# A change to a kernel

A Trainium2 kernel in raw Bass. Each change is traced through the code before it is run; then its result is given, and at the end why.

## The inputs

From the reference program:

~~~python
kernel_name = 'mk_vit_tower_d2_tok_img1024_r4_b74220'
~~~

The reference program's inputs, by name, type and shape:

~~~text
x: float32 [16, 3, 96, 96]
L0_tok_W1: float32 [768, 256]
L0_tok_b1: float32 [256]
L0_tok_W2: float32 [256, 256]
L0_tok_b2: float32 [256]
L0_attn_qkv_w: float32 [256, 768]
L0_attn_qkv_b: float32 [768]
L0_attn_out_w: float32 [256, 256]
L0_attn_out_b: float32 [256]
L0_attn_w1: float32 [256, 1024]
L0_attn_b1: float32 [1024]
L0_attn_w2: float32 [1024, 256]
L0_attn_b2: float32 [256]
L0_attn_g1: float32 [256]
L0_attn_be1: float32 [256]
L0_attn_g2: float32 [256]
L0_attn_be2: float32 [256]
L0_ffn_shared_up: float32 [2, 128, 256]
L0_ffn_shared_down: float32 [2, 256, 128]
L0_ffn_routed_up: float32 [16, 128, 256]
L0_ffn_routed_down: float32 [16, 256, 128]
L0_ffn_router_w: float32 [16, 256]
L1_attn_Wq: float32 [256, 256]
L1_attn_bq: float32 [256]
L1_attn_Wk: float32 [256, 256]
L1_attn_bk: float32 [256]
L1_attn_Wv: float32 [256, 256]
L1_attn_bv: float32 [256]
L1_attn_Wo: float32 [256, 256]
L1_attn_bo: float32 [256]
L1_ffn_in_proj_w: float32 [4, 768, 256]
L1_ffn_in_proj_b: float32 [4, 768]
L1_ffn_out_proj_w: float32 [4, 256, 256]
L1_ffn_out_proj_b: float32 [4, 256]
L1_ffn_ln1_w: float32 [4, 256]
L1_ffn_ln1_b: float32 [4, 256]
L1_ffn_lin1_w: float32 [4, 1024, 256]
L1_ffn_lin1_b: float32 [4, 1024]
L1_ffn_lin2_w: float32 [4, 256, 1024]
L1_ffn_lin2_b: float32 [4, 256]
L1_ffn_ln2_w: float32 [4, 256]
L1_ffn_ln2_b: float32 [4, 256]
L1_ffn_gate_w: float32 [4, 256]
L1_ffn_gate_b: float32 [4]
~~~

## The kernel

This version passes the check below. Parts that the changes do not touch are left out, as marked.

~~~python
from collections import Counter
from contextlib import ExitStack
import numpy as np
import concourse.bass as bass
from concourse import mybir
F32 = mybir.dt.float32
F32R = mybir.dt.float32r
ALU = mybir.AluOpType
ACT = mybir.ActivationFunctionType
AX = mybir.AxisListType
P = 128
D = 256
C = D // P
IMAGES = 16
TOK = 36
HALVES = 2
HI = IMAGES // HALVES
NT = HI * TOK
HD = 16
HC = P // HD
PATCH = 768
KP = PATCH // P
FF = 1024
ROUTED, SHARED, TOPK = 16, 2, 4
EXPERTS, TOP2 = 4, 2
LN_EPS = 1e-5
ATTN_EPS = 1e-6
GROUPS = [(0, 3), (3, 3), (6, 2)]
SLOTS = 3
PITCH = SLOTS * TOK
MARGIN = (SLOTS - 1) * TOK
PADDED = MARGIN + HI * PITCH
TILE = 512
RING = 5
STAGES = 2
RT = 96
RB = NT // RT
UB = 4
WB = 4
HID = 8
def bias_columns():
    names = [("tok_b1", 2), ("tok_b2", 2), ("l0_qk_b", 4), ("l0_out_b", 2), ("l0_b1", 8), ("l0_b2", 2),
             ("g1", 2), ("be1", 2), ("g2", 2), ("be2", 2), ("l1_out_b", 2)]
    for e in range(EXPERTS):
        names += [(f"e{e}_qk_b", 4), (f"e{e}_out_b", 2), (f"e{e}_b1", 8), (f"e{e}_b2", 2),
                  (f"e{e}_g1", 2), (f"e{e}_be1", 2), (f"e{e}_g2", 2), (f"e{e}_be2", 2)]
    at, out = 0, {}
    for name, n in names:
        out[name] = (at, n)
        at += n
    return out, at
TOK_TILES = (PATCH + D) * D // (P * TILE)
ATT_ALONE = 4 * D * D // (P * TILE)
BLOCK_TILES = ATT_ALONE + 2 * D * FF // (P * TILE)
MOE_TILES = SHARED + ROUTED
ATT_TILES = [TOK_TILES] + [TOK_TILES + BLOCK_TILES + MOE_TILES + ATT_ALONE + e * BLOCK_TILES for e in range(EXPERTS)]
K_MEAN = 0
K_BLOCK = K_MEAN + P
K_DELTA = K_BLOCK + PITCH
K_IDENT = K_DELTA + TOK
K_FIRST = K_IDENT + P
K_EYE8 = K_FIRST + RB * ROUTED
K_ONES = K_EYE8 + HI
K_SHAPE = K_ONES + P
def shape_constants():
    k = np.zeros((P, K_SHAPE), np.float32)
    k[:, K_MEAN:K_MEAN + P] = 1.0 / D
    r = np.arange(PITCH)
    k[:PITCH, K_BLOCK:K_BLOCK + PITCH] = r[:, None] // TOK == r[None] // TOK
    k[:PITCH, K_DELTA:K_DELTA + TOK] = r[:, None] % TOK == np.arange(TOK)[None]
    k[:, K_IDENT:K_IDENT + P] = np.eye(P)
    k[:, K_FIRST:K_FIRST + RB * ROUTED] = np.arange(RB * ROUTED) % ROUTED != 0
    k[:HI, K_EYE8:K_EYE8 + HI] = np.eye(HI)
    k[:, K_ONES:K_ONES + P] = 1.0
    return k
def build_tower(nc, patches, weights, biases, vbias, hbias, router, gate, gate_b, constants, out, mixed):
    bcol, nbias = bias_columns()
    tiles = weights.shape[1] // TILE
    with ExitStack() as ctx:
        def sb(name, shape, dt=F32):
            return ctx.enter_context(nc.sbuf_tensor(name, shape, dt))
        def sem(name):
            return ctx.enter_context(nc.semaphore(name))
        u_ring = [ctx.enter_context(nc.psum_tensor(f"u_ring{i}", [P, TILE], F32)) for i in range(UB)]
        w_ring = [ctx.enter_context(nc.psum_tensor(f"w_ring{i}", [P, TILE], F32)) for i in range(WB)]
# ... lines 86 to 99 left out
        xr = sb("xr", [P, HALVES, C, NT])
# ... lines 101 to 132 left out
        with nc.sbuf_tensor("gb", [P, 2, NT], F32) as gb, \
                nc.sbuf_tensor("gth", [ROUTED, HALVES, NT], F32R) as gth, \
                nc.sbuf_tensor("gtl", [ROUTED, HALVES, NT], F32R) as gtl:
            pass
        qks = sb("qks", [P, C, 3, NT], F32R)
        with nc.sbuf_tensor("patch_raw", [P, HALVES, KP, NT], F32) as patch_raw, \
                nc.sbuf_tensor("patch_h", [P, HALVES, KP, NT], F32R) as patch_h, \
                nc.sbuf_tensor("patch_l", [P, HALVES, KP, NT], F32R) as patch_l:
            pass
        with nc.sbuf_tensor("head_products", [PITCH, 2, HD ** 3], F32) as head_products:
            pass
        qkx = sb("qkx", [P, HC, C, 3, NT], F32R)
        with nc.sbuf_tensor("av", [P, C, HC, NT], F32) as av:
# ... lines 146 to 156 left out
        patch_split = sem("patch_split")
        u_full, u_taken = sem("u_full"), sem("u_taken")
        d_full, d_taken = sem("d_full"), sem("d_taken")
        a_split = sem("a_split")
        norm_in = sem("norm_in")
# ... lines 162 to 188 left out
        flat = "p h c n -> p (h c n)"
        hb = xr[:].rearrange(flat)[:, 0:3 * D]
        hq = t2[0:PITCH].rearrange(flat)[:, 0:4 * D]
        hp = av[0:PITCH].rearrange("p c s n -> p (c s n)")[:, 0:HD ** 3]
        hv_p = head_products
        units = [(hv, g) for hv in range(HALVES) for g in range(len(GROUPS))]
        cube = [HD, HD, HD]
        SHARE = 6
        def value_products(u, heads):
            m, na = GROUPS[units[u][1]][1] * TOK, heads.stop - heads.start
            val = hq[0:m, D * (2 + u % 2):D * (3 + u % 2)].rearrange("p (b d) -> p d b", d=HD)
            shape = [m, na, HD, HD]
            return (hv_p[0:m, u % 2].rearrange("p (a d b) -> p a d b", a=HD, b=HD)[:, heads],
                    (h_s(u).rearrange("p (a b) -> p a b", b=HD)[:, heads].unsqueeze(2).to_broadcast(shape),
                     val.unsqueeze(1).to_broadcast(shape)))
        def h_s(u):
            return e_t[0:GROUPS[units[u][1]][1] * TOK, u % 2, 0:D]
        block = ctx.enter_context(nc.Block())
        def bc(name, i):
            return bias[:, bcol[name][0] + i:bcol[name][0] + i + 1]
        class Tally:
            def __init__(self, eng):
                self.eng, self.n = eng, Counter()
            def up(self, s, by=1):
                self.n[s.name] += by
                return s, by
            def more(self, s, by=1):
                self.n[s.name] += by
                self.eng.wait_ge(s, self.n[s.name])
            def own(self, s):
                self.eng.wait_ge(s, self.n[s.name])
            def room(self, s, used, size):
                if used >= size:
                    self.eng.wait_ge(s, used - size + 1)
        steps = [(hv, c, g) for hv in range(HALVES) for c in range(C) for g in range(len(GROUPS))]
        J, G = len(steps), len(GROUPS)
        ROUNDS = range(-2, J + 1)
        STAGE = {G - 3 + G * c: c for c in range(C)}
        PREPARE = {G - 2 + G * c: c for c in range(C)}
        N2_VAR = -1
        GATE_LOGITS = -2
        OUT_P = 2 * J // 3 + 1
        N1_VAR = OUT_P + 2
        FF_TILES = [("up", 0), ("up", 1), ("down", 0), ("up", 2), ("down", 1), ("down", 2), ("up", 3), ("down", 3)]
        LEAD, BETWEEN = 5, 3
        FF_REST = ([(1, i) for i in range(LEAD)]
                   + [(hv, i) for i in range(LEAD, len(FF_TILES)) for hv in range(HALVES)])
        FF_ORDER = [(0, i) for i in range(LEAD)] + FF_REST
        LATE = 2 * sum(way == "up" for way, _ in FF_TILES[BETWEEN:LEAD])
        made = [(hv, FF_TILES[i][1]) for hv, i in FF_ORDER if FF_TILES[i][0] == "up"]
        eaten = [(hv, FF_TILES[i][1]) for hv, i in FF_ORDER if FF_TILES[i][0] == "down"]
        aided = {blk: [i for i in range(ATT_TILES[blk] + ATT_ALONE + RING, ATT_TILES[blk] + BLOCK_TILES + RING - 1)
                       if i < tiles] for blk in range(1 + EXPERTS)}
        MOE_AHEAD, moe_tile = RING - 2, ATT_TILES[0] + BLOCK_TILES
        moe_aided = {e: moe_tile + e + MOE_AHEAD for e in range(1, MOE_TILES)}
        all_aided = list(range(STAGES)) + [i for blk in aided for i in aided[blk]] + list(moe_aided.values())
        EARLY = range(2, 1 + EXPERTS)
        def u_rounds(softmax, before, base):
            u, out = base + 2 * C, {}
            for j in ROUNDS:
                if 0 <= j + 1 < J:
                    u += 1
                    out["scores", steps[j + 1][:2]] = u
                u += softmax and 0 <= j < J
                if 0 <= j - 1 < J:
                    hv, c, g = steps[j - 1]
                    u += GROUPS[g][1]
                    out[hv, c] = u
                u += 2 * (j in STAGE) + HALVES * (before and j == N2_VAR) + (j == N1_VAR)
            return out, u + 2
        norm_u, ff_u = HALVES, HALVES * FF // P
        av_full = []
        banks_u = HALVES * C + 2 * norm_u
        for blk in range(1 + EXPERTS):
            products_at, banks_u = u_rounds(blk > 0, blk > 1, banks_u)
            av_full.append(products_at)
            banks_u += ff_u
            if blk == 0:
                banks_u += norm_u + HALVES * (SHARED + 2 * ROUTED) + 2 * norm_u
        @block.gpsimd
        def _(pool):
            def load(i):
                pool.dma_start(stage[:, i % STAGES], weights[:, TILE * i:TILE * (i + 1)]
                               ).then_inc(stage_dma[i % STAGES], 16)
            t = Tally(pool)
            def expand_v(c):
                for s in range(SLOTS):
                    r = slice(TOK * s, TOK * (s + 1))
                    g = sum(ni > s for _, ni in GROUPS)
                    to, come = (ap[:, 0:g].bitcast(F32).rearrange("p g (l d) -> p (g l) d", l=2)[:, :, P * c:P * (c + 1)]
                                for ap in (vm[r, s], vs[r]))
                    pool.dma_start(to, come).then_inc(v_dma[c], 16)
# ... lines 281 to 286 left out
            for i in range(tiles):
                if i == ATT_TILES[0] + 3:
                    pool.wait_ge(u_full, HALVES * C)
                    nc.gpsimd.memset(qkx[:].bitcast(F32), 0.0).then_inc(zeroed, 1)
                if i == ATT_TILES[1] - ATT_ALONE + RING:
# ... lines 292 to 304 left out
                if i in first_tile:
                    blk, part = first_tile[i]
                    if part == 0:
# ... lines 308 to 310 left out
                        t.more(v_split)
                        pool.wait_ge(u_taken, av_full[blk][0, 0])
                        expand_v(0)
                    else:
                        pool.wait_ge(u_taken, av_full[blk][0, 1])
                        expand_v(1)
                raw = stage[:, i % STAGES]
# ... lines 318 to 325 left out
                nc.gpsimd.tensor_tensor(wl[:, i % RING], raw, wh[:, i % RING].bitcast(F32),
                                        ALU.subtract).then_inc(w_ready, 1 + (i in all_aided))
                if i + STAGES < tiles and i + STAGES not in all_aided:
                    pool.wait_ge(w_ready, 2 * (i + 1))
                    load(i + STAGES)
        @block.sync
        def _(sp):
# ... lines 333 to 341 left out
            for n in range(1 + EXPERTS):
# ... lines 343 to 357 left out
                def extract(blk, hv, c):
                    sp.wait_ge(u_taken, av_full[blk][hv, c])
                    for s in range(HC):
                        r = slice(HD * s, HD * (s + 1))
                        sp.dma_start(t1[r, hv, c], av[r, c, s]).then_inc(av_dma[hv][c], 16)
                if n == 1:
                    sp.wait_ge(zeroed, 4)
                def expand(c, scored=None):
                    t.more(qk_split)
                    if scored:
                        sp.wait_ge(u_taken, scored)
                    for s in range(HC):
                        r = slice(HD * s, HD * (s + 1))
                        sp.dma_start(qkx[r, s, c].bitcast(F32), qks[r, c].bitcast(F32)).then_inc(qk_dma[c], 16)
# ... lines 372 to 393 left out
        def _(pe):
            t = Tally(pe)
            n = Counter()
            def u_bank():
                t.room(u_taken, n["u"], UB)
                n["u"] += 1
                return u_ring[(n["u"] - 1) % UB]
            def d_bank():
                t.room(d_taken, n["d"], WB)
                n["d"] += 1
                return w_ring[(n["d"] - 1) % WB]
            def product(o, lhs, rhs, start, stop):
                first = nc.tensor.matmul(o, lhs[0], rhs[0], start=start, stop=False)
                second = nc.tensor.matmul(o, lhs[0], rhs[1], start=False, stop=False)
                if n["tiles_done"]:
                    first.then_inc(w_used, n["tiles_done"])
                    n["tiles_done"] = 0
                if n["hid_done"]:
                    second.then_inc(hid_used, n["hid_done"])
                    n["hid_done"] = 0
                return nc.tensor.matmul(o, lhs[1], rhs[0], start=False, stop=stop)
            def tile(i):
                pe.wait_ge(w_ready, 2 * (n["tile"] + i + 1))
                return (n["tile"] + i) % RING
            def done(k):
                n["tile"] += k
                n["tiles_done"] += k
            def w(s, col, width=P):
                return wh[:, s, col:col + width], wl[:, s, col:col + width]
            def a(hv, k, cols=slice(0, NT)):
                return ah[:, hv, k, cols], al[:, hv, k, cols]
            def feature_mean(o, src, full):
                for k in range(C):
                    last = nc.tensor.matmul(o[:, 0:NT], kshape[:, K_MEAN:K_MEAN + P], src[:, k],
                                            start=(k == 0), stop=(k == C - 1))
                last.then_inc(full, 1)
            def mean(src, hv, added=None):
                if added:
                    pe.wait_ge(d_taken, added)
                else:
                    t.more(norm_in)
                feature_mean(d_bank(), src[:, hv], d_full)
            def variance(hv):
                t.more(squared)
                feature_mean(u_bank(), t2[:, hv], u_full)
            def norms(src, residual):
                ends = [n["d"] - C * (HALVES - 1 - hv) if residual else None for hv in range(HALVES)]
                for hv in range(HALVES):
                    mean(src, hv, ends[hv])
                for hv in range(HALVES):
                    variance(hv)
            def linear2(hv, s, bank, full):
                for m in range(2):
                    o = bank()[:, 0:NT]
                    for k in range(C):
                        last = product(o, w(s, P * (2 * m + k)), a(hv, k), k == 0, k == C - 1)
                    last.then_inc(full, 1)
                return last
            def prepare(hv, c, with_v=True, with_qk=True, ahead=0):
                if with_qk:
                    if c == 0:
                        t.more(a_split)
                    for i in range(2):
                        s, o = tile(ahead + i), u_bank()[:, 0:NT]
                        for k in range(C):
                            last = product(o, w(s, P * (C * c + k)), a(hv, k), k == 0, k == C - 1)
                        last.then_inc(u_full, 1)
                if c == 0 and with_v:
                    s = tile(2)
                    for i0, ni in GROUPS:
                        o = d_bank()[0:ni * TOK, 0:D]
                        for k in range(C):
                            last = product(o, a(hv, k, slice(TOK * i0, TOK * (i0 + ni))),
                                           w(s, D * k, D), k == 0, k == C - 1)
                        last.then_inc(d_full, 1)
            def image_logits():
                t.more(xm_ready)
                for hv in range(HALVES):
                    o = d_bank()[0:HI, 0:EXPERTS]
                    for k in range(C):
                        last = nc.tensor.matmul(o, xm[:, hv, k], gt[:, EXPERTS * k:EXPERTS * (k + 1)],
                                                start=(k == 0), stop=(k == C - 1))
                    last.then_inc(d_full, 1)
            def spread_gates():
                t.more(wx_ready)
                for hv in range(HALVES):
                    nc.tensor.matmul(d_bank()[:, 0:EXPERTS * HI], kshape[0:HI, K_ONES:K_ONES + P],
                                     wx[:, hv].rearrange("i e j -> i (e j)"), start=True, stop=True).then_inc(d_full, 1)
            def attention(blk):
                softmax, before = blk > 0, blk > 1
                first, xr_before = n["tile"], n["d"]
                scores = {}
                def out_proj(hv):
                    t.more(a_split)
                    n["tile"] = first + 3
                    linear2(hv, tile(0), d_bank, d_full)
                    n["tile"] = first
                    return n["d"]
                def images(step):
                    hv, c, g = step
                    i0, ni = GROUPS[g]
                    for i in range(ni):
                        at = PITCH * (i0 + i) + MARGIN - TOK * i
                        yield (slice(at, at + ni * TOK), slice(TOK * (i0 + i), TOK * (i0 + i + 1)),
                               i == 0, i == ni - 1)
                for c in range(C):
                    prepare(0, c, with_qk=c > 0 or blk not in EARLY)
                if before:
                    for hv in range(HALVES):
                        mean(xr, hv, xr_before - C * (HALVES - 1 - hv))
                for j in ROUNDS:
                    if j + 2 < J:
                        hv, c, g = steps[j + 2]
                        r = slice(0, GROUPS[g][1] * TOK)
                        if g == 0 and softmax:
                            t.more(pads_ready)
                            t.more(qk_dma[c], 16 * HC)
                        if softmax:
                            o = d_bank()[r, 0:HC * TOK]
                            for padded, own, start, stop in images(steps[j + 2]):
                                last = nc.tensor.matmul(o, qpad[:, c, padded], qkx[:, :, c, 2, own], start=start, stop=stop)
                            last.then_inc(d_full, 1)
                    if 0 <= j + 1 < J:
                        hv, c, g = steps[j + 1]
                        r = slice(0, GROUPS[g][1] * TOK)
                        if g == 0 and not softmax:
                            t.more(pads_ready)
                            t.more(qk_dma[c], 16 * HC)
                        o = u_bank()[r, 0:HC * TOK]
                        for padded, own, start, stop in images(steps[j + 1]):
                            last = product(o, (kpad[:, 0, c, padded], kpad[:, 1, c, padded]),
                                           (qkx[:, :, c, 0, own], qkx[:, :, c, 1, own]), start, stop and not softmax)
                        if softmax:
                            t.more(mx_ready)
                            last = nc.tensor.matmul(o, block_w[r, r], mx[r, (j + 1) % 2], start=False, stop=True)
                        last.then_inc(u_full, 1)
                        scores[j + 1] = n["u"]
                    if 0 <= j < J:
                        r = slice(0, GROUPS[steps[j][2]][1] * TOK)
                        pe.wait_ge(u_taken, scores[j])
                        o = (u_bank() if softmax else d_bank())[r, 0:HC * TOK]
                        nc.tensor.matmul(o, kshape[r, K_BLOCK:K_BLOCK + r.stop], e_t[r, j % 2], start=True, stop=True
                                         ).then_inc(u_full if softmax else d_full, 1)
                    if 0 <= j - 1 < J:
                        hv, c, g = steps[j - 1]
# ... lines 539 to 543 left out
                        for i in range(ni):
                            o = u_bank()[:, 0:HC * TOK]
                            product(o, (vm[r, i, g, P * c:P * (c + 1)], vm[r, i, g, D + P * c:D + P * (c + 1)]),
                                    (eh[r, (j - 1) % 3], el[r, (j - 1) % 3]), True, True
                                    ).then_inc(u_full, 1)
                    if j in STAGE:
                        prepare(1, STAGE[j], with_v=False)
                    if j in PREPARE:
                        prepare(1, PREPARE[j], with_qk=False)
                        if PREPARE[j] == C - 1:
                            n["tiles_done"] += 3
                    if before and j == N2_VAR:
                        for hv in range(HALVES):
                            variance(hv)
                    if blk == 1 and j == GATE_LOGITS:
                        image_logits()
                    if blk == 1 and j == GATE_LOGITS + 2:
                        spread_gates()
                    if j == OUT_P:
                        residual = out_proj(0)
                    if j == OUT_P + 1:
                        mean(xr, 0, residual)
                    if j == N1_VAR:
                        variance(0)
# ... lines 568 to 577 left out
                ff(0, 2)
                pe.wait_ge(d_taken, residual)
                feature_mean(u_bank(), xr[:, 1], u_full)
                if LEAD > BETWEEN:
                    ff(0, BETWEEN)
# ... lines 583 to 587 left out
                for hv, i in FF_REST:
                    if (hv, i) == (0, len(FF_TILES) - 1) and blk + 1 in EARLY:
                        prepare(0, 0, with_v=False, ahead=len(FF_TILES))
                    ff(hv, i)
                end()
            def feed_forward():
                acc, before = {}, t.n[hid_ready.name]
                slots = {pair: 2 * k for k, pair in enumerate(made)}
                def fold(hv):
                    acc[hv] = [d_bank() for _ in range(C)]
                def tile_products(hv, i):
                    way, p = FF_TILES[i]
                    s = tile(i)
                    if way == "up":
                        linear2(hv, s, u_bank, u_full)
                    else:
                        for b in range(2):
                            block = slots[hv, p] + b
                            pe.wait_ge(hid_ready, before + block + 1)
                            for m in range(C):
                                last = product(acc[hv][m][:, 0:NT], w(s, P * (2 * b + m)),
                                               (hid[:, block % HID, 0], hid[:, block % HID, 1]),
                                               p == 0 and b == 0, p == len(FF_TILES) // 2 - 1 and b == 1)
                                if p == len(FF_TILES) // 2 - 1 and b == 1:
                                    last.then_inc(d_full, 1)
# ... lines 613 to 615 left out
                def end():
                    n["tile"] += len(FF_TILES)
                    n["hid"] += 2 * len(made)
                    t.up(hid_ready, 2 * len(made))
                return tile_products, fold, end
            def back(u):
                if u >= 0:
                    m = GROUPS[units[u][1]][1] * TOK
                    t.more(back_dma[u % 2], 16)
                    for c in range(C):
                        nc.tensor.transpose(d_bank()[:, 0:m], rs[0:m, u % 2, P * c:P * (c + 1)],
                                            kshape[0:m, K_IDENT:K_IDENT + m]).then_inc(d_full, 1)
            for hv in range(HALVES):
                t.more(patch_split)
                for m in range(C):
                    o = u_bank()[:, 0:NT]
                    for k in range(KP):
                        b = KP * m + k
                        s = tile(b // 4)
                        last = product(o, w(s, P * (b % 4)), (patch_h[:, hv, k], patch_l[:, hv, k]),
                                       k == 0, k == KP - 1)
                    last.then_inc(u_full, 1)
            done(3)
            s = tile(0)
            pe.wait_ge(k_ready, 1)
            for hv in range(HALVES):
                t.more(a_split)
# ... lines 643 to 667 left out
            E = SHARED + ROUTED
            for e in range(E + 1):
                if e < E:
                    s = tile(1 if e else 0)
                    for hv in range(HALVES):
                        o = u_bank()[:, 0:NT]
                        for k in range(C):
                            last = product(o, w(s, P * k), a(hv, k), k == 0, k == C - 1)
                        last.then_inc(u_full, 1)
                        if e >= SHARED:
                            if e == SHARED and hv == 0:
                                pe.wait_ge(d_taken, gates)
                            r = e - SHARED
                            o = u_bank()[:, 0:NT]
                            pick = eye_w[:, r:r + 1].to_broadcast([ROUTED, P])
                            nc.tensor.matmul(o, pick, gth[:, hv], start=True, stop=False)
                            nc.tensor.matmul(o, pick, gtl[:, hv], start=False, stop=True
                                             ).then_inc(u_full, 1)
                if e:
                    s = tile(0)
# ... lines 688 to 697 left out
                    done(1)
            norms(h, True)
            t.more(a_split, HALVES)
            for u in range(len(units) + 3):
# ... lines 702 to 717 left out
            done(1)
            norms(h, True)
            for e in range(EXPERTS):
                attention(1 + e)
            norms(xr, True)
        @block.scalar
        def _(act):
            t = Tally(act)
            n = Counter()
            def bank():
                t.more(u_full)
                n["u"] += 1
                return u_ring[(n["u"] - 1) % UB]
            def rsqrt(hv):
                o = bank()[:, 0:NT]
                nc.scalar.activation(rstd[:, hv], o, ACT.Ln, bias=eps_t[:, 0:1]).then_inc(*t.up(u_taken))
                t.own(u_taken)
                nc.scalar.activation(rstd[:, hv], rstd[:, hv], ACT.Exp, scale=-0.5).then_inc(*t.up(r_ready))
            def squares(hv, mean_taken=d_taken, _one=1):
                t.more(dve_in)
                for c, s in enumerate((mean_taken, squared)):
                    nc.scalar.activation(t2[:, hv, c], t1[:, hv, c], ACT.Square).then_inc(s, 1)
            def affine(hv, g, b):
                t.more(dve_in)
                for c in range(C):
                    last = nc.scalar.activation(ah[:, hv, c], t2[:, hv, c], ACT.Identity,
                                                scale=bc(g, c), bias=bc(b, c))
                last.then_inc(*t.up(act_out))
            def norms(g=None, b=None):
                for hv in range(HALVES):
                    squares(hv)
                for hv in range(HALVES):
                    rsqrt(hv)
                if g:
                    for hv in range(HALVES):
                        affine(hv, g, b)
            def round_tile(i):
                t.more(aid_dma[i % STAGES], 16)
                if i >= RING:
                    act.wait_ge(w_used, i - RING + 1)
                nc.scalar.activation(wh[:, i % RING], stage[:, i % STAGES], ACT.Copy).then_inc(w_high, 1)
            def attention(blk, qk_bias, norm1, before, f, b1):
                softmax = blk > 0
                def prepare(hv, c, qk_bias=qk_bias):
                    for i, dst in ((0, t1), (1, t2)):
                        o = bank()[:, 0:NT]
                        nc.scalar.activation(dst[:, hv, c], o, ACT.Identity, bias=bc(qk_bias, 2 * i + c)
                                             ).then_inc(*t.up(u_taken))
                    if not softmax:
                        for _m in range(2):
                            t.more(dve_in)
                            nc.scalar.activation(xr[:, hv, c], xr[:, hv, c], ACT.Exp).then_inc(*t.up(act_out))
                for c in range(C):
                    if c or blk not in EARLY:
                        prepare(0, c)
                if blk in EARLY:
                    round_tile(aided[blk - 1][-1])
                for j in ROUNDS:
                    if j == N1_VAR:
                        squares(0)
                    if 0 <= j + 1 < J:
                        r = slice(0, GROUPS[steps[j + 1][2]][1] * TOK)
                        o = bank()[r, 0:HC * TOK]
                        t.room(ps_ready, n["e"], 2)
                        n["e"] += 1
                        score_f, sc = (ACT.Exp, HD ** -0.5) if softmax else (ACT.Identity, 1.0)
                        nc.scalar.activation(e_t[r, (j + 1) % 2], o, score_f, scale=sc).then_inc(*t.up(u_taken))
                    if softmax and 0 <= j < J:
                        r = slice(0, GROUPS[steps[j][2]][1] * TOK)
                        o = bank()[r, 0:HC * TOK]
                        nc.scalar.activation(rs[r, j % 2], o, ACT.Ln).then_inc(*t.up(u_taken))
                        t.own(u_taken)
                        nc.scalar.activation(rs[r, j % 2], rs[r, j % 2], ACT.Exp, scale=-1.0
                                             ).then_inc(*t.up(r_ready))
                    if 0 <= j - 1 < J:
                        hv, c, g = steps[j - 1]
                        i0, ni = GROUPS[g]
                        if g == 0:
                            if n["av", c]:
                                act.wait_ge(av_dma[1 - hv][c], 16 * HC * ((n["av", c] + 1) // 2))
                            n["av", c] += 1
                        for i in range(ni):
                            o = bank()[:, 0:HC * TOK].rearrange("p (s q) -> p s q", q=TOK)
                            at = TOK * (i0 + i)
                            nc.scalar.activation(av[:, c, :, at:at + TOK], o, ACT.Copy
                                                 ).then_inc(*t.up(u_taken))
                    if before and j == N2_VAR - 1:
                        for hv in range(HALVES):
                            squares(hv)
                    if blk == 1 and j == GATE_LOGITS + 1:
                        for hv in range(HALVES):
                            t.more(dve_in)
                            nc.scalar.activation(ge[:, hv], gl[:, hv], ACT.Exp).then_inc(*t.up(act_out))
                    if j in STAGE:
                        prepare(1, STAGE[j])
                    if before and j == N2_VAR:
                        for hv in range(HALVES):
                            rsqrt(hv)
                    if j == N1_VAR:
                        rsqrt(0)
                affine(0, *norm1)
                todo = [bc(b1, 2 * p + m) for _, p in made for m in range(2)]
                def hiddens(k):
                    for _ in range(k):
                        hidden(f, todo.pop(0))
                hiddens(4)
                n["u"] += 1
                t.up(u_full)
                squares(1, *t.up(u_taken))
                hiddens(LATE)
                if not softmax:
                    nc.scalar.preload_act_table_set("natural_log_exp_and_others")
                rsqrt(1)
                affine(1, *norm1)
                high = [i for i in aided[blk]]
                for blocks_first, free in ((4, 1), (2, 2), (2, 1), (2, 1)):
                    hiddens(blocks_first)
                    for i in high[:free]:
                        round_tile(i)
                    high = high[free:]
                if blk + 1 in EARLY:
                    prepare(0, 0, f"e{blk}_qk_b")
                for i in high[:-1] if blk + 1 in EARLY else high:
                    round_tile(i)
            def hidden(f, b):
                o = bank()[:, 0:NT]
                t.room(hid_ready, n["hf"], 2)
                nc.scalar.activation(hf[:, n["hf"] % 2], o, f, **({"bias": b} if b is not None else {})
                                     ).then_inc(*t.up(u_taken))
                n["hf"] += 1
            for i in range(STAGES):
                round_tile(i)
            act.wait_ge(k_ready, 1)
            for hv in range(HALVES):
                for m in range(C):
                    o = bank()[:, 0:NT]
                    nc.scalar.activation(t1[:, hv, m], o, ACT.Silu, bias=bc("tok_b1", m)).then_inc(*t.up(u_taken))
            nc.scalar.preload_act_table_set("natural_log_exp_and_others")
            norms()
            norms("g1", "be1")
            attention(0, "l0_qk_b", ("g2", "be2"), False, ACT.Gelu, "l0_b1")
            nc.scalar.preload_act_table_set("natural_log_exp_and_others")
            norms()
# ... lines 861 to 863 left out
            for e in range(SHARED + ROUTED):
                for hv in range(HALVES):
                    hidden(ACT.Gelu, None)
                    if e >= SHARED:
                        o = bank()[:, 0:NT]
                        nc.scalar.activation(gb[:, n["gb"] % 2], o, ACT.Copy).then_inc(*t.up(u_taken))
                        n["gb"] += 1
                if e in moe_aided:
# ... lines 872 to 882 left out
        def _(dve):
# ... lines 884 to 886 left out
            def step(ins):
                ins.then_inc(*t.up(dve_step))
                t.own(dve_step)
            def tell(ins, s):
                ins.then_inc(*t.up(s))
                t.own(s)
            def banks(k=1):
                n["u"] += k
            def taken():
                n["u"] += 1
                dve.wait_ge(u_taken, n["u"])
            def bank():
                t.more(d_full)
                n["d"] += 1
                return w_ring[(n["d"] - 1) % WB]
            def take(ins):
                ins.then_inc(*t.up(d_taken))
                t.own(d_taken)
            def split(src, hv):
                step(v.tensor_copy(ah[:, hv], src))
                tell(v.tensor_tensor(al[:, hv], src, ah[:, hv].bitcast(F32), ALU.subtract), a_split)
            def affine(dst, hv, g, b):
                for c in range(C):
                    step(v.tensor_scalar(dst[:, hv, c], t2[:, hv, c], bc(g, c), bc(b, c), ALU.mult, ALU.add))
            def low(src, hv, g, b):
                affine(src, hv, g, b)
                t.more(act_out)
                tell(v.tensor_tensor(al[:, hv], src[:, hv], ah[:, hv].bitcast(F32), ALU.subtract), a_split)
            def center(src, hv, from_u=False):
                if from_u:
                    n["u"] += 1
                    dve.wait_ge(u_full, n["u"])
                    o = u_ring[(n["u"] - 1) % UB][:, 0:NT]
                else:
                    o = bank()[:, 0:NT]
                    t.up(d_taken)
                tell(v.tensor_tensor(t1[:, hv], src[:, hv], o.unsqueeze(1).to_broadcast([P, C, NT]), ALU.subtract),
                     dve_in)
            def normal(dst, hv, s=None):
                t.more(r_ready)
                ins = v.tensor_tensor(dst[:, hv], t1[:, hv], rstd[:, hv].unsqueeze(1).to_broadcast([P, C, NT]), ALU.mult)
                if s is not None:
                    tell(ins, s)
                else:
                    step(ins)
            def norms(src, dst, g=None, b=None, last=False, then=None):
                for hv in range(HALVES):
                    center(src, hv)
                banks(HALVES)
                for hv in range(HALVES):
                    normal(t2 if g else dst, hv, then if last or not g else dve_in)
                if g:
                    for hv in range(HALVES):
                        (affine if last else low)(dst, hv, g, b)
            def residual(dst, src, b, halves=range(HALVES)):
                for hv in halves:
                    for c in range(C):
                        o = bank()[:, 0:NT]
                        if b:
                            take(v.scalar_tensor_tensor(dst[:, hv, c], o, bc(b, c), src[:, hv, c], ALU.add, ALU.add))
                        else:
                            take(v.tensor_tensor(dst[:, hv, c], o, src[:, hv, c], ALU.add))
            def gated(e, hv):
                for c in range(C):
                    step(v.tensor_tensor(by_image(rstd[:])[:, c], by_image(xr[:, hv])[:, c],
                                         wimg[:, hv, e].unsqueeze(2).to_broadcast([P, HI, TOK]), ALU.mult))
                last = v.tensor_tensor(h[:, hv], h[:, hv], rstd[:], ALU.add)
                if e == EXPERTS - 1:
                    tell(last, out_ready)
                else:
                    step(last)
            def images(ap):
                return ap[:, :, MARGIN:PADDED].rearrange("p c (i w) -> p c i w", w=PITCH)[:, :, :, 0:TOK]
            def by_image(ap):
                return ap.rearrange("p c (i q) -> p c i q", q=TOK)
            def image_gates(stage):
                for hv in range(HALVES):
                    if stage == 0:
                        step(v.tensor_reduce(xm[:, hv], by_image(x[:, hv]), AX.X, ALU.add))
                        ins = v.tensor_scalar(xm[:, hv], xm[:, hv], 1.0 / TOK, None, ALU.mult)
                        if hv:
                            tell(ins, xm_ready)
                        else:
                            step(ins)
                    if stage == 1:
                        step(v.memset(lg1[:, hv], -3e38))
                        take(v.tensor_tensor(lg1[:, hv, 0:EXPERTS], bank()[0:HI, 0:EXPERTS], gtb[0:HI], ALU.add))
                        step(v.max(top1[:, hv], lg1[:, hv]))
                        tell(v.tensor_scalar(gl[:, hv], lg1[:, hv, 0:EXPERTS], top1[:, hv, 0:1], None, ALU.subtract),
                             dve_in)
                    if stage == 2:
                        t.more(act_out)
                        ex, total = ge[:, hv], sel_n[0:HI, 0:1]
                        step(v.tensor_reduce(total, ex, AX.X, ALU.add))
                        step(v.reciprocal(total, total))
                        step(v.tensor_scalar(ex, ex, total, None, ALU.mult))
                        keep = select(lg1[:, hv, 0:EXPERTS], top1[:, hv:hv + 1, TOP2 - 1:TOP2],
                                      kshape[0:HI, K_FIRST:K_FIRST + EXPERTS], TOP2, HI, 1, EXPERTS,
                                      sm[0:HI, 0:2 * EXPERTS].rearrange("p (a n) -> p a n", a=2))
                        step(v.tensor_tensor(keep, keep, ex, ALU.mult))
                        ins = v.tensor_tensor(wx[:, hv], keep.unsqueeze(2).to_broadcast([HI, EXPERTS, HI]),
                                              kshape[0:HI, K_EYE8:K_EYE8 + HI].unsqueeze(1)
                                              .to_broadcast([HI, EXPERTS, HI]), ALU.mult)
                        if hv:
                            tell(ins, wx_ready)
                        else:
                            step(ins)
                    if stage == 3:
                        o = bank()[:, 0:EXPERTS * HI].rearrange("p (e i) -> p e i", i=HI)
                        take(v.tensor_copy(wimg[:, hv], o))
            def attention(softmax, src, blk, res, out_b, norm_dst, norm1):
                before = blk > 1
                def prepare(hv, c, with_v=True, with_qk=True):
                    if with_qk:
                        stage_qk(hv, c)
                        pad_qk(hv, c)
                    if with_v and c == 0:
                        prepare_v(hv)
                def stage_qk(hv, c):
                    banks(2)
                    dve.wait_ge(u_taken, n["u"])
                    q, k, ex = t1[:, hv, c], t2[:, hv, c], xr[:, hv, c]
                    if not softmax:
                        for m in (q, k):
                            tell(v.tensor_scalar(ex, m, 0.0, None, ALU.min), dve_in)
# ... lines 1012 to 1015 left out
                    n["att", c] += 1
                    step(v.tensor_copy(qks[:, c, 0], q))
                    step(v.tensor_copy(qks[:, c, 2], k))
                    tell(v.tensor_tensor(qks[:, c, 1], q, qks[:, c, 0].bitcast(F32), ALU.subtract), qk_split)
                def pad_qk(hv, c):
                    q, k = t1[:, hv, c], t2[:, hv, c]
                    row = lambda ap: ap.rearrange("p (i q) -> p i q", q=TOK)
                    v.tensor_copy(images(kpad[:, 0])[:, c], row(k))
                    ins = v.tensor_tensor(images(kpad[:, 1])[:, c], row(k), row(qks[:, c, 2].bitcast(F32)), ALU.subtract)
                    if softmax:
                        ins = v.tensor_copy(images(qpad)[:, c], row(q))
                    tell(ins, pads_ready)
                def prepare_v(hv):
                    dve.wait_ge(vb_dma, 16 * (blk + 1))
                    for d in range(C):
                        if n["vs"]:
                            dve.wait_ge(v_dma[d], 16 * SLOTS * n["vs"])
                    n["vs"] += 1
                    for g, (i0, ni) in enumerate(GROUPS):
                        r = slice(0, ni * TOK)
                        o = bank()[r, 0:D]
                        take(v.tensor_tensor(vf[r], o, vb[r, blk % 2], ALU.add))
                        step(v.tensor_copy(vs[r, g, 0:D], vf[r]))
                        last = v.tensor_tensor(vs[r, g, D:2 * D], vf[r], vs[r, g, 0:D].bitcast(F32), ALU.subtract)
                        if g < len(GROUPS) - 1:
                            step(last)
                    tell(last, v_split)
                def own_products(hv):
                    for c in range(C):
                        t.more(av_dma[hv][c], 16 * HC)
                    split(t1[:, hv], hv)
                if softmax and blk not in EARLY:
                    split(src[:, 0], 0)
                for c in range(C):
                    prepare(0, c, with_qk=c > 0 or blk not in EARLY)
                for j in ROUNDS:
                    if blk == 1 and 0 <= j - GATE_LOGITS < 4:
                        image_gates(j - GATE_LOGITS)
                    if before and j == N2_VAR - 1:
                        for hv in range(HALVES):
                            center(xr, hv)
                    if before and j == N2_VAR + 1:
                        for hv in range(HALVES):
                            normal(t2, hv)
                            affine(xr, hv, f"e{blk - 2}_g2", f"e{blk - 2}_be2")
                    if before and j == N2_VAR + 2:
                        for hv in range(HALVES):
                            gated(blk - 2, hv)
                    if j == OUT_P:
                        own_products(0)
                    if j == OUT_P + 1:
                        residual(xr, res, out_b, [0])
                    if j == N1_VAR:
                        center(xr, 0)
                    if j == N1_VAR + 1:
                        normal(t2, 0, dve_in)
                    if softmax and j + 2 < J:
                        m = GROUPS[steps[j + 2][2]][1] * TOK
                        lim = shift[0:m, j % 2]
                        o = bank()[0:m, 0:HC * TOK].rearrange("p (s k) -> p s k", k=TOK)
                        v.tensor_reduce(lim, o, AX.X, ALU.max, negate=True).then_inc(*t.up(d_taken))
                    banks(0 <= j + 1 < J)
                    scores_u = n["u"]
                    if 0 <= j < J:
                        r = slice(0, GROUPS[steps[j][2]][1] * TOK)
                        i = j % 2
                        if softmax:
                            banks()
                            t.more(r_ready)
                        else:
                            o = bank()[r, 0:HC * TOK]
                            take(v.tensor_scalar(rs[r, i], o, ATTN_EPS, None, ALU.max))
                            step(v.reciprocal(rs[r, i], rs[r, i]))
                        v.tensor_tensor(e_t[r, i], e_t[r, i], rs[r, i], ALU.mult).then_inc(*t.up(dve_step))
                    if softmax and j + 2 < J:
                        t.own(d_taken)
                        v.tensor_tensor(mx[0:m, j % 2],
                                        kshape[0:m, K_DELTA:K_DELTA + TOK].unsqueeze(1).to_broadcast([m, HC, TOK]),
# ... lines 1094 to 1101 left out
                    if j in STAGE:
                        if softmax and STAGE[j] == 0:
                            split(src[:, 1], 1)
                        stage_qk(1, STAGE[j])
                    if j in PREPARE:
                        dve.wait_ge(u_taken, scores_u)
                        pad_qk(1, PREPARE[j])
                        prepare(1, PREPARE[j], with_qk=False)
                    if before and j == N2_VAR:
                        banks(HALVES)
                    if j == N1_VAR:
# ... lines 1113 to 1115 left out
                def hiddens(k):
                    for _ in range(k):
                        b = next(blocks)
                        used = first - 1 if b < HID else first + 2 * eaten.index(made[(b - HID) // 2]) + b % 2
                        hidden(False, b % HID, used)
                dve.wait_ge(av_dma[1][0], t.n[av_dma[1][0].name] + 16 * HC)
                hiddens(4)
                own_products(1)
                residual(xr, res, out_b, [1])
                center(xr, 1, from_u=True)
                hiddens(LATE)
                banks()
                normal(t2, 1, dve_in)
                low(norm_dst, 1, *norm1)
                hiddens(2 * len(made) - 6 - LATE)
                if blk + 1 in EARLY:
                    split(src[:, 0], 0)
                hiddens(2)
                if blk + 1 in EARLY:
                    prepare(0, 0, with_v=False)
            def hidden(by_gate, slot=None, used=None):
                taken()
# ... lines 1138 to 1200 left out
            def heads_back(u):
                if u >= 0:
                    hv, g = units[u]
                    i0, ni = GROUPS[g]
                    for c in range(C):
                        take(v.tensor_copy(t1[:, hv, c, TOK * i0:TOK * (i0 + ni)], bank()[:, 0:ni * TOK]))
            def split_patches(hv):
                dve.wait_ge(patch_dma[hv], 16)
                step(v.tensor_copy(patch_h[:, hv], patch_raw[:, hv]))
                tell(v.tensor_tensor(patch_l[:, hv], patch_raw[:, hv], patch_h[:, hv].bitcast(F32), ALU.subtract),
                     patch_split)
# ... lines 1212 to 1220 left out
            for hv in range(HALVES):
                banks(C)
                dve.wait_ge(u_taken, n["u"])
                split(t1[:, hv], hv)
            for hv in range(HALVES):
# ... lines 1226 to 1284 left out
def blocks(w, order):
    k, m = w.shape[0] // P, w.shape[1] // P
    b = w.reshape(k, P, m, P)
    return b.transpose((1, 2, 0, 3) if order == "mk" else (1, 0, 2, 3)).reshape(P, -1)
def expert_pairs(w1, w2):
    a, b = blocks(w1, "mk"), blocks(w2, "km")
    order = [(a, 0), (a, 1), (b, 0), (a, 2), (b, 1), (b, 2), (a, 3), (b, 3)]
    return [m[:, TILE * p:TILE * (p + 1)] for m, p in order]
def attention_weights(wq, wk, wv, wo):
    return [blocks(wq, "mk"), blocks(wk, "mk"), blocks(wv, "km"), blocks(wo, "mk")]
def kernel(**inputs):
# ... lines 1296 to 1306 left out
    for up, down in zip(ups, downs):
# ... lines 1308 to 1340 left out
    args = [nc.dram_tensor(k, v.shape, mybir.dt.from_np(v.dtype), kind="ExternalInput").ap()
            for k, v in arrays.items()]
    out = nc.dram_tensor("out", (HALVES, P, C, NT), F32, kind="ExternalOutput").ap()
    mixed = nc.dram_tensor("mixed", (IMAGES, HD, TOK, HD), F32, kind="Internal").ap()
# ... lines 1345 to 1348 left out
def blocks_narrow(w):
    return w.reshape(C, P, -1).transpose(1, 0, 2).reshape(P, -1)
~~~

## The check

Each version is built for the chip and then run in the instruction-level simulator with its race detector on. The run must end, and the outputs must be finite and agree with the reference within bounds. A version can fail by a data race, a semaphore race, a deadlock, NaN or inf, wrong values, a read of memory that it has not written, or a refusal by the build. The simulator fills memory that was never written with NaN and refuses most reads of bytes that still belong to an earlier tile.

## Change 1, to the kernel above

~~~diff
--- before.py
+++ after.py
@@ -225,7 +225,7 @@
         ROUNDS = range(-2, J + 1)
         STAGE = {G - 3 + G * c: c for c in range(C)}
         PREPARE = {G - 2 + G * c: c for c in range(C)}
-        N2_VAR = -1
+        N2_VAR = -2
         GATE_LOGITS = -2
         OUT_P = 2 * J // 3 + 1
         N1_VAR = OUT_P + 2
@@ -496,11 +496,14 @@
                         at = PITCH * (i0 + i) + MARGIN - TOK * i
                         yield (slice(at, at + ni * TOK), slice(TOK * (i0 + i), TOK * (i0 + i + 1)),
                                i == 0, i == ni - 1)
-                for c in range(C):
-                    prepare(0, c, with_qk=c > 0 or blk not in EARLY)
+                if blk not in EARLY:
+                    prepare(0, 0)
+                prepare(0, 1)
                 if before:
                     for hv in range(HALVES):
                         mean(xr, hv, xr_before - C * (HALVES - 1 - hv))
+                if blk in EARLY:
+                    prepare(0, 0, with_qk=False)
                 for j in ROUNDS:
                     if j + 2 < J:
                         hv, c, g = steps[j + 2]
@@ -770,6 +773,9 @@
                 for c in range(C):
                     if c or blk not in EARLY:
                         prepare(0, c)
+                if before:
+                    for hv in range(HALVES):
+                        squares(hv)
                 if blk in EARLY:
                     round_tile(aided[blk - 1][-1])
                 for j in ROUNDS:
@@ -801,9 +807,6 @@
                             at = TOK * (i0 + i)
                             nc.scalar.activation(av[:, c, :, at:at + TOK], o, ACT.Copy
                                                  ).then_inc(*t.up(u_taken))
-                    if before and j == N2_VAR - 1:
-                        for hv in range(HALVES):
-                            squares(hv)
                     if blk == 1 and j == GATE_LOGITS + 1:
                         for hv in range(HALVES):
                             t.more(dve_in)
@@ -1046,14 +1049,17 @@
                     split(t1[:, hv], hv)
                 if softmax and blk not in EARLY:
                     split(src[:, 0], 0)
-                for c in range(C):
-                    prepare(0, c, with_qk=c > 0 or blk not in EARLY)
+                if blk not in EARLY:
+                    prepare(0, 0)
+                prepare(0, 1)
+                if before:
+                    for hv in range(HALVES):
+                        center(xr, hv)
+                if blk in EARLY:
+                    prepare(0, 0, with_qk=False)
                 for j in ROUNDS:
                     if blk == 1 and 0 <= j - GATE_LOGITS < 4:
                         image_gates(j - GATE_LOGITS)
-                    if before and j == N2_VAR - 1:
-                        for hv in range(HALVES):
-                            center(xr, hv)
                     if before and j == N2_VAR + 1:
                         for hv in range(HALVES):
                             normal(t2, hv)
~~~

### Trace

1. Hunks in order.
 - `N2_VAR` goes from -1 to -2. This shifts the u-bank count in `u_rounds`, PE `variance`, ACT `rsqrt`, DVE `banks(HALVES)`, `normal`/`affine` and `gated`.
 - PE: for blk 2..4 the two xr means now come before the V products. This concerns `w_ring`, `d_full` and `d_taken`.
 - ACT: `squares` now precede `round_tile(aided[blk-1][-1])`. This touches t1, t2, `dve_in`, `d_taken` and `squared`.
 - ACT: the old `squares` at round `N2_VAR - 1` are removed.
 - DVE: `prepare(0, 1)`, then both `center`, then V. The old `center` inside round -2 is removed.

2. `EARLY = range(2, 1 + EXPERTS)` is {2,3,4}, and `before` is blk > 1, so both hold for the same blocks. For blk 0 and 1, PE and DVE run `prepare(0,0)` and `prepare(0,1)` as before; in `prepare`, V belongs to c == 0 only. Those blocks are unchanged.

3. u-bank count. `ROUNDS = range(-2, 13)`. At j=-2 no step has j+1 >= 0, so PE only calls `variance` twice, ACT calls `rsqrt` twice, and DVE adds `banks(2)`. At j=-1 all three count the step 0 scores. `u_rounds` adds HALVES at j=-2, before `out["scores", ...]` of step 0, which matches PE order. The counts agree, so `scored` and `av_full` follow.

4. d-bank order. Let X be `xr_before`. PE now allocates mean0 = X, mean1 = X+1, V0..V2 = X+2..X+4, max0 = X+5. DVE consumes center0, center1, three V banks, then the j=-2 reduce. The pairing by `w_ring[(n["d"] - 1) % WB]` is the same on both sides.

5. Could `center` overwrite q or k in t1 and t2? On DVE, `pad_qk(0,1)` is the last reader of t1[:,0,1] and t2[:,0,1] and ends in `tell(ins, pads_ready)`, which waits. c=0 was padded at the end of the previous feed-forward. `center` writes t1 after that, and `squares` write t2 after `t.more(dve_in)`. Closed.

6. Are t2, rstd and xr safe one round earlier? `variance` waits `t.more(squared)`. `normal` at j=-1 waits `r_ready`, which follows the PE read of t2. `affine` rewrites xr after both means reached `d_full`, which the centers awaited. `gated` reads rstd and xr at j=0; the next `rsqrt` writing rstd is at round 11. ACT `prepare(1,0)` overwrites t1[:,1,0] only after PE products that wait for the a_split of `split(src[:, 1], 1)`, later on DVE at j=0. Closed.

7. Can moving `squares` ahead of `round_tile` make a cycle? `ATT_ALONE` = 4, `BLOCK_TILES` = 12, `RING` = 5, so `aided[blk-1][-1]` = ATT_TILES[blk-1] + 15 = first tile T plus 3. The means need no weights, and the products ahead of them use T+1. V uses T+2. None waits for T+3, so the squares do not wait on what they delay. No cycle in the printed lines.

8. Who increments `d_taken` around the moved V? DVE `center` only counts, with `t.up(d_taken)` and no instruction. The real increments come from ACT: `for c, s in enumerate((mean_taken, squared))` puts +1 on `d_taken` from the c=0 square of each half (S0, S1). V drains increment it from DVE by `take(v.tensor_tensor(vf[r], o, vb[r, blk % 2], ALU.add))`. Two engines thus feed one semaphore.

9. PE waits by `t.room(d_taken, n["d"], WB)`, which is used-4+1:
 - mean0 waits `added` = X-2, mean1 waits X;
 - V0 waits X-1, V1 waits X, V2 waits X+1;
 - max0 at j=-2 waits X+2.
 All of X is established at mean1. For V2, the wait >= X+1 is intended to mean that bank X, mean0's, is free, so S0 is the intended increment.

10. Can another increment meet X+1? DVE runs center0, center1, then `bank()`, which waits d_full >= X+3, and V0's `take` adds +1. PE issued V0 before its V2 wait, so V0's drain can run then. ACT runs S0 after `dve_in`, independently. Nothing DVE waits for between center0 and V0's drain comes from the squares: the printed waits are `dve_in`, which DVE raises itself, `vb_dma`, `v_dma` and `d_full`. The `t.own(d_taken)` in `take` demands X+3, but only after V0's increment was issued. So S0 and V0's increment are unordered, and either can bring `d_taken` from X to X+1. Engines run independently and meet only through semaphores, as the Trainium skill's architecture overview states.

11. Might w_ready order them indirectly? V waits w_ready for tile T+2; the tile ACT rounds after the squares is T+3, so no. The loads behind `vb_dma` are in left-out lines, but they fill a `vb` slot counted by 16*(blk+1), and no printed line ties them to these squares. `v_dma` counts the previous expansions.

12. Does the version before have the same exposure? There V was X..X+2, means X+3 and X+4, max0 X+5, max1 X+6. V2 waits X-1, mean0 waits X, mean1 X+1 and max0 X+2: all are V drains by DVE, each waited by `own`, before any center. max1 at j=-1 waits X+3, the third V drain, which precedes the squares. max2 at j=0 waits X+4, and by then PE has passed `t.more(squared)` twice, so S0 and S1 are in. Partial waits never fell among mixed increments. The change breaks that: V2 (X+1) and max0 (X+2) both wait before `variance`.

13. Is data damaged? If V0's drain meets the V2 wait, center0 has already read bank X, because `tell` waited for `dve_in`. If it counts toward X+2 for max0, center1 is likewise complete. So the PSUM overwrite looks harmless and the values would stay right. The fault is in which increment satisfies the wait, not in the numbers.

14. Weighing. Counts, banks and t1/t2 lifetimes hold, and no deadlock or wrong value appears. The remaining fault is the ambiguous `d_taken` wait of PE at V2 in block 2, with S0 on ACT and the V0 drain on DVE unordered. The race detector is expected to report it as a semaphore race, first in block 2.

Verdict before the run: it fails with a semaphore race (chance of passing: 17 in 100).

### Result

The version failed with a semaphore race.

~~~text
SemaphoreRace: DVE (I-9325) increments semaphore 116:d_taken from 116 to 117 and is not ordered after PE (I-3679)'s wait for it >= 115, which can be met by Activation (I-6810) (incremented it to 115) and also by this update: on hardware the wait may pass after either.
~~~

## Trying a fix

Step 10 found it: with X = 114, PE's V2 wait for 115 is met by Activation's S0, while DVE's V0 drain, 116 to 117 here, is unordered. The drain can be made to follow both squares; a wait between the centers and V supplies that and keeps the new order.

~~~diff
--- before.py
+++ after.py
@@ -1056,4 +1056,5 @@
                     for hv in range(HALVES):
                         center(xr, hv)
+                    t.own(d_taken)
                 if blk in EARLY:
                     prepare(0, 0, with_qk=False)
~~~

DVE's tally is X+2 after the centers, so V0's increment follows both squares and lies after all that V2's wait for X+1 and max0's for X+2 count. The squares need only the centers and block preparation, already required, and the failing run had V0's increment come third, so a cycle looks unlikely. The rest is the risk that the first message hid a buffer race in the earlier norm, or one in left-out lines. Chance of passing: 85 in 100.

The patched version passed the check.

The pass bears the cause out: `t.own(d_taken)` waits for X+2 before V, so V0's increment follows both squares and lies after everything that the waits for X+1 and X+2 count. That cures the fault. DVE's V drains no longer overlap Activation's squares that raise `d_taken`, while the means stay early. No printed line needs the same mend. The patched version was not run on a chip.

## Why change 1 failed

For a wait for at least a count, an increment that it did not count is safe if it is ordered after the wait, or after the increments that the wait counted. The message reports one that is ordered after neither.

Before the change the waits for X+1 and X+2 counted V drains of DVE, which `take` put one after another and ahead of both centers, hence ahead of the squares.

By the printed code a chip keeps right values. Not run on a chip.

The trace in hindsight. The forecast was right. Steps 8 to 10 decided it: two engines on `d_taken`, and V2's wait at X+1. Step 12 is false in one clause: it lists V2 at X-1, mean0 at X, mean1 at X+1 and max0 at X+2 and says "all are V drains by DVE". Counts X-1 and X come before any V drain of this block; X+1 and X+2 are V0's and V1's. Its conclusion stands, since both drains precede the centers there. Step 11 left the `vb_dma` loads open in omitted lines; the result settles that nothing there orders the pair. Step 13's harmlessness follows from the code and was not run. The max0 wait at X+2 had the same exposure; the patched version removes it too.

To carry over. When bank uses are reordered on a ring whose "taken" semaphore is incremented by more than one engine, recompute the threshold of each wait on it and, unless the waits that the waiting engine has already passed show enough increments in to meet that threshold, check that every increment that the wait does not count is ordered after that wait or after the increments it counts, even where the bank itself is already free.
